# A change to a kernel

A Trainium2 kernel in raw Bass. Each change is traced through the code before it is run; then its result is given, and at the end why.

## The inputs

From the reference program:

~~~python
kernel_name = 'mk_seq_postln_d2_jaxref_r8_9ca7a5'
~~~

The reference program's inputs, by name, type and shape:

~~~text
L0_attn_x: float32 [8, 512, 128]
L0_attn_w_qkv: float32 [384, 128]
L0_attn_w_out: float32 [128, 128]
L0_attn_gamma: float32 [128]
L0_attn_beta: float32 [128]
L0_ffn_keys: float32 [16, 128]
L0_ffn_w1: float32 [16, 512, 128]
L0_ffn_b1: float32 [16, 512]
L0_ffn_w2: float32 [16, 128, 512]
L0_ffn_b2: float32 [16, 128]
L0_ffn_rw: float32 [16, 128]
L0_ffn_rb: float32 [16]
L1_attn_W_write: float32 [128, 128]
L1_attn_W_read: float32 [128, 128]
L1_attn_decay: float32 []
L1_attn_log_alpha: float32 []
L1_ffn_Wr: float32 [128, 8]
L1_ffn_Wg: float32 [8, 128, 512]
L1_ffn_Wu: float32 [8, 128, 512]
L1_ffn_Wd: float32 [8, 512, 128]
~~~

## The kernel

This version passes the check below. Parts that the changes do not touch are left out, as marked.

~~~python
from contextlib import ExitStack
import concourse.bass as bass
from concourse import mybir
F32 = mybir.dt.float32
BF16 = mybir.dt.bfloat16
U32 = mybir.dt.uint32
I32 = mybir.dt.int32
ALU = mybir.AluOpType
ACT = mybir.ActivationFunctionType
AX = mybir.AxisListType.X
P = 128
D = 128
B, L = 8, 512
T = L // P
NT = B * T
H, HD = 16, 8
HALF = 16
G = 4
WIN = [0, 96, 192, 288, 384]
# ... lines 20 to 26 stand in the diff
S2 = TILE // P
HID = 512
NC_H = HID // P
CH = 512
E0, K0 = 16, 4
E1, K1 = 8, 2
REGION = B * L + TILE
# ... lines 34 to 43 left out
WD_AT = 2 * E1 * HID
SCALE = float(HD) ** -0.5
# ... lines 46 to 50 left out
C_IDENT, C_NEG, C_IOTA, C_BASE, C_NHALF, C_ROW, C_STEP = 0, 128, 130, 146, 162, 166, 167
C_NMAT, C_CAUSAL = 183, 183 + L
C_EVEN = C_CAUSAL + L
C_COLS = C_EVEN + 1
CB_IDENT, CB_TRI, CB_ONES, CB_BAND, CB_SEL = 0, 128, 256, 384, 896
CB_COLS = CB_SEL + H * P
# ... lines 57 to 60 left out
LOOK = 2
class Chain:
    def __init__(self, eng, sem, base=0):
        self.eng, self.sem, self.base, self.n = eng, sem, base, 0
    def link(self, ins):
        ins.then_inc(self.sem, 1)
        self.n += 1
        self.eng.wait_ge(self.sem, self.base + self.n)
        return ins
# ... lines 70 to 75 left out
def bc(ap, axis, n):
    ap = ap.unsqueeze(axis)
    shape = list(ap.shape)
    shape[axis] = n
    return ap.to_broadcast(shape)
def program(nc, x_in, w_all, wq_s, wk_s, wv_t, wo_t, gamma, beta, keys_t, rw_t, rb, b1, b2,
            w_write, w_read_t, decay, log_alpha, wr, const, const_b, out):
    ctx = ExitStack()
    with ctx:
        scope = ctx
        def sb(name, shape, dt=F32):
            return scope.enter_context(nc.sbuf_tensor(name, shape, dt))
# ... lines 88 to 93 left out
        ident = cf[:, C_IDENT:C_IDENT + P]
# ... lines 95 to 138 left out
        x1f = sb("x1f", [P, T, D])
# ... lines 140 to 173 left out
        wo = sb("wo", [P, P])
# ... lines 175 to 177 left out
        rstd = sb("rstd", [P, T])
        xh = sb("xh", [P, T, D])
        xn_t = sb("xn_t", [P, L])
# ... lines 181 to 195 stand in the diff
        w1_lo = sb("w1_lo", [P, 3 * E1 * HID], BF16)
        scope = ExitStack()
        xt = sb("xt", [P, RING, 2, TILE], BF16)
# ... lines 199 to 214 left out
        x2_t = sb("x2_t", [P, L + 1])
        vv = sb("vv", [P, T, D])
        pm = [sb(f"pm{e}", [P, L - e * P]) for e in range(T)]
# ... lines 218 to 224 left out
        w_hi, w_lo = [w0_hi, w1_hi], [w0_lo, w1_lo]
        s_bank = [pb("s0"), pb("s1")]
        t_bank = [pb("t0"), pb("t1")]
# ... lines 228 to 239 stand in the diff
        tiles = [max_tiles(E0, K0), max_tiles(E1, K1)]
        experts = [E0, E1]
        top = [K0, K1]
        xs = [nc.dram_tensor(f"xs{n}", [experts[n] * REGION, XW], BF16).ap() for n in range(2)]
# ... lines 244 to 251 stand in the diff
         to_init) = [
# ... lines 253 to 260 stand in the diff
                "to_init").split()]
        def pair_of(name):
            return [sem(name + "0"), sem(name + "1")]
# ... lines 264 to 274 left out
        scattered1 = pair_of("scattered1_")
        o_stored = pair_of("o_stored")
# ... lines 277 to 282 stand in the diff
        def experts_of(eng, n, first, count):
            which = {nc.tensor: mybir.EngineType.PE, nc.scalar: mybir.EngineType.Activation}[eng]
# ... lines 285 to 301 left out
        def over_attention(eng, body, ch=None, steps=0):
# ... lines 303 to 320 left out
        def _(sp):
            for dst, src in [(xres[:, 0:T, :], x_tiles[:, 0:T, :]), (cf[:, 0:C_NMAT], const[:, 0:C_NMAT]),
# ... lines 323 to 329 left out
                sp.dma_start(dst, src).then_inc(loaded, 16)
            for dst, src in [(xres[:, T:NT, :], x_tiles[:, T:NT, :]), (wo[:, :], wo_t), (b1_sb[:, :], b1),
                             (wr_sb[:, :], wr), (cf[:, C_NMAT:C_COLS], const[:, C_NMAT:C_COLS])]:
                sp.dma_start(dst, src).then_inc(loaded_later, 16)
# ... lines 334 to 348 left out
            def expert_tiles(n):
# ... lines 350 to 363 left out
                def group(g):
                    back = 0 if type(g) is int and g == 0 else LOOK
                    rows = rows_of(RING * g - back, RING + back)
                    for u in range(RING):
# ... lines 368 to 373 left out
                        before = g if u >= LOOK else g - 1
                        slot = (u - LOOK) % RING
                        if not (type(before) is int and before == 0):
                            sp.wait_ge(y_stored[n][slot], 16 * S2 * before)
# ... lines 378 to 416 left out
        def _(pool):
            def rows_from(n):
                k_n = top[n]
                for par in range(2):
                    ins = pool.iota(x1p[:, par, :, 0:k_n, 2 * D:XW].bitcast(I32), [[P * k_n, T], [1, k_n]],
# ... lines 422 to 429 stand in the diff
            pool.memset(b2t[:, :], 0.0)
            pool.memset(tail_rows[:, :, 0:2 * D], 0.0)
# ... lines 432 to 438 stand in the diff
                pool.tensor_tensor(rstd[:, :], ve[:, :], nhalf, ALU.pow).then_inc(rstd_ready, 1)
            def low_of(win, w, g):
                pool.wait_ge(exp_done, G * win + g + 1)
                width = 4 * NQ[w]
                pool.tensor_tensor(prob_lo[:, g, 0:width], prob[:, g % 2, 0:width], prob_hi[:, g, 0:width],
                                   ALU.subtract).then_inc(low_odd, 1)
            def body(b, i, par, prev, nxt, nxt2):
                for w in range(NW):
                    low_of(b * NW + w, w, 1)
                    if prev == 2 and w > 0:
# ... lines 449 to 455 left out
                    low_of(b * NW + w, w, 3)
                    if prev == 2 and w > 0:
                        scatter(0, par, w - 1, range(K0 // 2, K0))
                    if w == 1 and prev:
                        rstd_of_y(b)
                    if w == 3 and prev:
                        low_rows(0, b - 1, 1 - par)
                    if w < CPB_0:
                        pool.wait_ge(hi_done, CPB_0 * b + w + 1)
                        at = (b * CPB_0 + w) * CH
                        pool.tensor_tensor(w0_lo[:, bass.ds(at, CH)], w_raw[:, w % 2, :],
                                           w0_hi[:, bass.ds(at, CH)], ALU.subtract).then_inc(lo_done, 1)
            def rstd_of_y(count):
                pool.wait_ge(var2_ready, count)
                pool.tensor_tensor(rstd2[:, :], ve2[:, :], nhalf, ALU.pow).then_inc(rstd2_ready, 1)
            def scatter(n, par, t, ks):
                for k in ks:
                    at = t * top[n] + k
# ... lines 474 to 476 left out
            def low_rows(n, b, par):
                pool.wait_ge(x1_high, B * n + b + 1)
                pool.tensor_tensor(x1p[:, par, :, 0, D:2 * D], x1f[:, :, :],
                                   x1p[:, par, :, 0, 0:D], ALU.subtract).then_inc(x1_low, 1)
# ... lines 481 to 489 left out
            def low_weights(b, i, par, k):
                c = CPB_1 * b + k
                pool.wait_ge(hi_done, CHUNKS_0 + c + 1)
                pool.tensor_tensor(w1_lo[:, bass.ds(c * CH, CH)], w_raw[:, (par * CPB_1 + k) % 2, :],
                                   w1_hi[:, bass.ds(c * CH, CH)], ALU.subtract).then_inc(lo_done, 1)
# ... lines 495 to 504 left out
            def store_tiles(n):
                def group(g):
                    for u in range(RING):
# ... lines 508 to 510 left out
                        for s in range(S2):
                            pool.indirect_dma_start(
                                out=yt[n][:, :], out_offset=bass.IndirectOffsetOnAxis(to_now[:, u, s:s + 1], 0),
                                in_=ysb[:, u, s, :], in_offset=None, bounds_check=B * L * top[n] - 1,
# ... lines 515 to 529 left out
            pool.memset(x2_t[:, 0:1], 0.0).then_inc(init_done, 1)
            rows_from(1).then_inc(to_init, 1)
            rstd_of_y(B + 1)
            over_batches(pool, linear_body)
            store_tiles(1)
            over_batches(pool, final_body)
# ... lines 536 to 541 stand in the diff
            dve.scalar_tensor_tensor(out=g_route[:, :], in0=keys_sb[:, 0, :], scalar=2.0, in1=keys_sb[:, 1, :],
                                     op0=ALU.mult, op1=ALU.add)
            dve.wait_ge(routes_ready, 1)
            ch.link(dve.tensor_tensor(c_route[:, :], rb_sb[:, :], rt_lg[:, 0, :], ALU.subtract))
            dve.tensor_reduce(fours[:, :], ident[:, RING:P].rearrange("p (a b) -> p a b", b=RING)[:, :, 0], AX.X, ALU.add)
            dve.tensor_copy(b2t[0:E0, :], b2_raw[0:E0, :])
            ch.link(dve.tensor_copy(b2_hi[32:32 + E0, :], b2_raw[32:32 + E0, :]))
            ch.link(dve.tensor_tensor(b2t[32:32 + E0, :], b2_raw[32:32 + E0, :], b2_hi[32:32 + E0, :], ALU.subtract))
            def stats(src, st, m, v, ready):
                for t in range(T):
                    ins = dve.bn_stats(st[:, t, :], src(t))
                ch.link(ins)
# ... lines 554 to 556 left out
                ch.link(ins)
# ... lines 558 to 560 left out
            def prep_xhat(b):
                dve.wait_ge(rstd_ready, b + 1)
                dve.wait_ge(xhat_turned, b)
                for t in range(T):
                    ins = dve.tensor_scalar(xh[:, t, :], xres[:, b * T + t, :], mv[:, t, 0:1], rstd[:, t:t + 1],
                                            ALU.subtract, ALU.mult)
                ins.then_inc(xhat_ready, 1)
            def prep_stack(b, par, j):
                dve.wait_ge(half_ready, 2 * G * b + j + 1)
                dst = (qst if j < G else kst)[:, par, j % G, :]
                dve.scalar_tensor_tensor(out=dst, in0=hi16[:, j % 2, :], scalar=neg_low[:, j // G:j // G + 1],
                                         in1=proj[STACK_BANK[j]][:, :], op0=ALU.mult,
                                         op1=ALU.add).then_inc(stack_ready, 1)
            def value_low(b, par):
                for part, (bank, ws) in enumerate(((proj[1], range(0, 4)), (proj[0], range(4, 5)))):
# ... lines 576 to 584 stand in the diff
                dve.tensor_reduce(nm[:, 4 * i:4 * i + 4], s_bank[i % 2][:, :].rearrange("p (t k) -> p t k", t=4),
                                  AX.X, ALU.max, negate=True).then_inc(max_done, 1)
            def prob_low(win, w, g):
                dve.wait_ge(exp_done, G * win + g + 1)
                width = 4 * NQ[w]
                dve.tensor_tensor(prob_lo[:, g, 0:width], prob[:, g % 2, 0:width], prob_hi[:, g, 0:width],
                                  ALU.subtract).then_inc(low_even, 1)
            def split_max(win):
# ... lines 593 to 606 stand in the diff
                    ch.link(dve.tensor_tensor(lg[:, :, :], lg_ps, bc(c_route[:, :], 1, T), ALU.add))
                else:
                    ch.link(dve.tensor_copy(lg[:, :, 0:E1], rt_lg[:, :, 0:E1]))
            def choose(n):
# ... lines 611 to 615 left out
                ch.link(ins)
# ... lines 617 to 619 left out
                ch.link(ins)
                dve.tensor_tensor(dtop[:, :, 0:k_n], mx8[:, :, 0:k_n], mx8[:, :, 0:1].to_broadcast([P, T, k_n]),
                                  ALU.subtract).then_inc(d_ready[n], 1)
                ch.link(dve.tensor_copy(idf[:, :, 0:k_n], ix8[:, :, 0:k_n]))
            def mark(n):
                e_n, k_n = experts[n], top[n]
                mk, oh = mask[:, :, 0:e_n], oneh[:, :, 0:k_n, 0:e_n]
                for k in range(k_n):
                    ins = dve.tensor_tensor(oh[:, :, k, :], bc(iota_e[:, 0:e_n], 1, T),
                                            idf[:, :, k:k + 1].to_broadcast([P, T, e_n]), ALU.is_equal)
                ch.link(ins)
                with nc.allow_low_precision(reason="the sums are 0 or 1"):
                    dve.tensor_reduce(mk, oh.rearrange("p t k e -> p t e k"), AX.X, ALU.add).then_inc(mask_ready[n], 1)
            def take_ranks(n, b, ranks):
                e_n = experts[n]
                dve.wait_ge(rank_ready[n], b + 1)
                dve.tensor_tensor(r2[:, :, 0:e_n], ranks[:, :, 0:e_n], bc(base_e[:, 0:e_n], 1, T),
                                  ALU.add).then_inc(rank_used[n], 1)
# ... lines 638 to 662 left out
            def tile_table(n):
# ... lines 664 to 682 left out
                dve.scalar_tensor_tensor(out=tile_e[:, 5:6], in0=tile_e[:, 2:3], scalar=tile_e[:, 3:4],
                                         in1=cnt[:, 0:1], op0=ALU.mult, op1=ALU.add).then_inc(table_ready[n], 1)
# ... lines 685 to 687 left out
                dve.tensor_copy(table[0:1, TILES:TILES + 1], xbank[0:1, 2 * P:2 * P + 1]).then_inc(table_kept[n], 1)
            def expert_tiles(n):
                def group(g):
                    ch = Chain(dve, tile_step[n], 2 * RING * g)
                    for u in range(RING):
# ... lines 693 to 699 left out
                        if n == 0:
                            for half in range(2):
# ... lines 702 to 704 left out
                                dve.tensor_tensor(h_lo[:, par, c, :], act_out[:, par, c, :], h_hi[:, par, c, :],
                                                  ALU.subtract).then_inc(split_done[n], 1)
                        else:
                            for c in range(NC_H):
                                dve.wait_ge(act_done[n], NC_H * j + c + 1)
                                dve.tensor_tensor(hid[:, par, c, :], act_out[:, par, c, :], h_bank[c][:, TILE:2 * TILE],
                                                  ALU.mult).then_inc(gated, 1)
                            for half in range(2):
                                c = slice(2 * half, 2 * half + 2)
                                dve.wait_ge(gated_high, 2 * j + half + 1)
                                dve.tensor_tensor(h_lo[:, par, c, :], hid[:, par, c, :], h_hi[:, par, c, :],
                                                  ALU.subtract).then_inc(split_done[n], 1)
# ... lines 717 to 720 left out
            def combine(n, b, count, par, ks):
# ... lines 722 to 725 left out
                for k in ks:
                    for t in range(T):
                        before = xres[:, b * T + t, :] if k == 0 else y[:, t, :]
# ... lines 729 to 738 left out
            def norm_apply(count, dst, ready):
                dve.wait_ge(rstd2_ready, count)
# ... lines 741 to 749 left out
            def linear_body(b, i, par, nxt, nxt2):
# ... lines 751 to 753 left out
                for e in range(T):
# ... lines 755 to 757 left out
                    dve.tensor_tensor(pm[e][:, :], ws_bank[e % 2][:, 0:L - e * P],
                                      decay_m[:, 0:L - e * P], ALU.mult).then_inc(decayed, 1)
# ... lines 760 to 763 left out
                dve.scalar_tensor_tensor(out=y3[:, :, :].rearrange("p t d -> p (t d)"),
                                         in0=x2w[:, :, :].rearrange("p t d -> p (t d)"), scalar=2.0,
                                         in1=r_bank[:, :], op0=ALU.mult, op1=ALU.add).then_inc(y3_ready, 1)
# ... lines 767 to 774 left out
                dve.wait_ge(x1_kept, B + b)
                for t in range(T):
                    ins = dve.tensor_scalar(x1f[:, t, :], y3[:, t, :], mv3[:, t, 0:1], rstd3[:, t:t + 1],
                                            ALU.subtract, ALU.mult)
                ins.then_inc(x1_ready, 1)
# ... lines 780 to 783 left out
                take_ranks(1, b, rank_ps)
# ... lines 785 to 789 left out
            def residual(b):
                dve.wait_ge(o_ready, b + 1)
                dve.scalar_tensor_tensor(out=y[:, :, :].rearrange("p t d -> p (t d)"),
                                         in0=xres[:, bass.ds(b * T, T), :].rearrange("p t d -> p (t d)"), scalar=2.0,
                                         in1=proj[0][:, :], op0=ALU.mult, op1=ALU.add).then_inc(y_ready, 1)
            def residual_stats(b):
                dve.wait_ge(y_ready, b + 1)
                y_stats()
            def normalise(b, i, par, kept=True):
                if kept:
                    dve.wait_ge(x1_kept, b - 1)
                dve.wait_ge(scattered[par], 16 * T * K0 * i)
                next_rows(0, par)
                norm_apply(b + 1, lambda t: x1f[:, t, :], x1_ready)
            def body(b, i, par, prev, nxt, nxt2):
                for w in range(NW):
                    win = b * NW + w
                    before, after = w > 0 or prev, w < NW - 1 or nxt
# ... lines 808 to 814 left out
                    if before:
                        beside = None
                        if w == 3 and prev:
# ... lines 818 to 824 stand in the diff
                        residual(b - 1)
                    if w == 4 and prev:
                        choose(0)
                    if w == 0 and prev == 2:
# ... lines 829 to 838 left out
                    if w == 1 and prev:
# ... lines 840 to 851 left out
                    if w == 4:
                        if nxt2:
                            prep_xhat(b + 2)
                        if prev:
# ... lines 856 to 858 left out
            for j in range(2 * G):
# ... lines 860 to 870 left out
            def counted(body, steps):
                start = ch.base + ch.n
                def one(b, i, par, nxt, nxt2):
                    if nxt:
                        ch.base, ch.n = start + steps * b, 0
                    body(b, i, par, nxt, nxt2)
# ... lines 877 to 883 stand in the diff
            residual_stats(B - 1)
            normalise(B - 1, B // 2 - 1, 1)
# ... lines 886 to 889 left out
            take_ranks(0, B - 1, rk_ps)
# ... lines 891 to 894 left out
            dve.tensor_tensor(decay_m[:, :], decay_m[:, :], causal, ALU.mult).then_inc(decay_ready, 1)
            dve.wait_ge(decay_ready, 1)
            dve.wait_ge(x1_kept, B)
# ... lines 898 to 903 left out
            dve.wait_ge(x1_kept, 2 * B)
            over_batches(dve, counted(final_body, DVE_STEPS_2))
        @block.scalar
        def _(act):
            for dst, src in [(wqs[:, :], wq_s), (wks[:, :], wk_s), (cb[:, :], const_b), (wv[:, :], wv_t)]:
                act.dma_start(dst, src).then_inc(loaded_act, 16)
            act.wait_ge(loaded, 16 * LOADS)
            def prep(b):
                act.wait_ge(xhat_turned, b + 1)
                nc.scalar.activation(xn_t[:, :], proj[0][:, :], ACT.Identity, bias=gb[:, 1:2],
                                     scale=gb[:, 0:1]).then_inc(xn_ready, 1)
            def half(b, j):
                act.wait_ge(proj_ready, 2 * G * b + j + 1)
                nc.scalar.copy(hi16[:, j % 2, :], proj[STACK_BANK[j]][:, :]).then_inc(half_ready, 1)
# ... lines 918 to 933 stand in the diff
                    act.wait_ge((low_even, low_odd)[g % 2], 2 * win + 1)
                width = 4 * NQ[w]
                nc.scalar.activation(prob[:, g % 2, 0:width], t_bank[g % 2][:, 0:width], ACT.Exp, scale=SCALE)
                nc.scalar.activation(prob_hi[:, g, 0:width], t_bank[g % 2][:, 0:width], ACT.Exp,
                                     scale=SCALE).then_inc(exp_done, 1)
            def high_rows(n, b, i, par):
                act.wait_ge(x1_ready, B * n + b + 1)
                act.wait_ge((scattered, scattered1)[n][par], 16 * T * top[n] * i)
                nc.scalar.copy(x1p[:, par, :, 0, 0:D], x1f[:, :, :]).then_inc(x1_high, 1)
            def spread(n, b, par):
                act.wait_ge(x1_low, B * n + b + 1)
                for t in range(T):
                    ins = nc.scalar.copy(x1p[:, par, t, 1:top[n], 0:2 * D].bitcast(F32),
                                         bc(x1p[:, par, t, 0, 0:2 * D].bitcast(F32), 1, top[n] - 1))
                ins.then_inc(x1_spread, 1)
            def keep(b):
                nc.scalar.copy(xres[:, bass.ds(b * T, T), :], x1f[:, :, :]).then_inc(x1_kept, 1)
            def copy_x1(b):
                act.wait_ge(x1_turned, b + 1)
                nc.scalar.copy(x1_t, proj[0][:, :]).then_inc(x1_copied, 1)
            def body(b, i, par, prev, nxt, nxt2):
                for w in range(NW):
                    win = b * NW + w
                    if w == 0 and nxt:
                        prep(b + 1)
                    if w in (2, 3) and nxt:
# ... lines 960 to 967 stand in the diff
                        copy_x1(b - 1)
                        high_rows(0, b - 1, i - 1 + par, 1 - par)
                    probs(win, w, 2)
                    probs(win, w, 3)
                    if w == 4 and prev:
# ... lines 973 to 982 left out
                    if w < CPB_0:
                        act.wait_ge(raw_in[w % 2], 16 * (CPB_0 // 2 * b + w // 2 + 1))
                        nc.scalar.copy(w0_hi[:, bass.ds((b * CPB_0 + w) * CH, CH)],
# ... lines 986 to 989 left out
            def expert_tiles(n):
                def take_out(j, u, use):
                    act.wait_ge(yp_ready[n], j + 1)
                    if not (type(use) is int and use == 0):
                        act.wait_ge(y_stored[n][u], 16 * S2 * use)
                    nc.scalar.copy(ysb[:, u, :, :], y_bank[u % 2][:, 0:S2 * D].rearrange("p (s d) -> p s d", s=S2)
                                   ).then_inc(y_done[n], 1)
                def group(g):
                    es = experts_of(act, n, RING * g, RING) if n == 0 else None
                    for u in range(RING):
# ... lines 1000 to 1011 left out
                        else:
# ... lines 1013 to 1018 left out
                            if not (type(j) is int and j < 2):
                                act.wait_ge(yp_ready[n], j - 1)
                            for half in range(2):
                                c = slice(2 * half, 2 * half + 2)
                                act.wait_ge(gated, NC_H * j + 2 * half + 2)
                                nc.scalar.copy(h_hi[:, par, c, :], hid[:, par, c, :]).then_inc(gated_high, 1)
                        if not (type(j) is int and j == 0):
# ... lines 1026 to 1029 left out
            def keep_x2_turned(b):
                act.wait_ge(x2_turned, b + 1)
                nc.scalar.copy(x2_t[:, 1:L + 1], proj[1][:, :]).then_inc(x2_copied, 1)
            def linear_body(b, i, par, nxt, nxt2):
                act.wait_ge(vv_ready, b + 1)
                nc.scalar.copy(vv[:, :, :].rearrange("p t d -> p (t d)"), v_bank[:, :]).then_inc(vv_copied, 1)
                if nxt:
                    keep_x2_turned(b + 1)
                act.wait_ge(x1_turned, B + b + 1)
                nc.scalar.copy(x1_t, xbank[:, :]).then_inc(x1_copied, 1)
# ... lines 1040 to 1042 left out
                keep(b)
                for k in range(CPB_1):
                    at = par * CPB_1 + k
# ... lines 1046 to 1051 stand in the diff
            nc.scalar.activation(dlog[:, :], dexp[:, :], ACT.Ln, bias=1.0).then_inc(dlog_ready, 1)
            act.wait_ge(wc_ready, 1)
            nc.scalar.activation(wc[:, :], avbank[:, 0:D], ACT.Identity, scale=alpha[:, 0:1])
            act.wait_ge(init_done, 1)
            prep(0)
            for j in range(2 * G):
# ... lines 1058 to 1064 stand in the diff
            route(0, B - 1)
            keep(B - 1)
            act.wait_ge(dlog_ready, 1)
# ... lines 1068 to 1070 left out
            act.wait_ge(init_done, 2)
# ... lines 1072 to 1075 left out
        def _(pe):
            pe.wait_ge(loaded, 16 * LOADS)
            pe.wait_ge(keys_ready, 1)
            pe.wait_ge(init_done, 1)
            pe.matmul(rt_lg[:, 0, :], ones_f[:, :], keys2[:, :], start=True, stop=True).then_inc(routes_ready, 1)
            pe.matmul(avbank[:, 0:D], ww_sb[:, 0, :], ww_sb[:, 1, :], start=True, stop=True).then_inc(wc_ready, 1)
            def turn(b):
                pe.wait_ge(xhat_ready, b + 1)
                for t in range(T):
                    ins = pe.transpose(proj[0][:, t * P:(t + 1) * P], xh[:, t, :], ident)
                ins.then_inc(xhat_turned, 1)
            def stacks(b, j):
                if j >= 1:
                    pe.wait_ge(stack_ready, 2 * G * b + max(j - 1, 1) + (j == 4))
                src = (wqs if j < G else wks)[:, (j % G) * P:(j % G + 1) * P]
                pe.matmul(proj[STACK_BANK[j]][:, :], src, xn_t[:, :], start=True, stop=True).then_inc(proj_ready, 1)
            def values(b):
                pe.wait_ge(stack_ready, 2 * G * b + 7)
# ... lines 1094 to 1097 left out
                pe.wait_ge(stack_ready, 2 * G * b + 8)
                pe.matmul(proj[0][:, 0:P], xn_t[:, WIN[4]:WIN[4] + P], wv[:, :], start=True,
                          stop=True).then_inc(v_ready, 1)
            def scores(win, w, par, g, first=False):
                if not first or g >= 2:
                    pe.wait_ge(max_done, G * win + g - 1)
                bank, rows, at = s_bank[g % 2], slice(32 * g, 32 * g + 32), slice(WIN[w], WIN[w] + P)
                pe.matmul(bank[:, :], ident_b, band4, start=True, stop=True)
                for t in range(4):
                    ins = pe.matmul(bank[:, t * P:(t + 1) * P], qst[rows, par, t, at], kst[rows, par, t, at],
                                    start=False, stop=True, skip_group_check=True)
                ins.then_inc(s_ready, 1)
            def scores_t(win, w, par, g):
                if g >= 2:
                    pe.wait_ge(exp_done, G * win + g - 1)
                rows, nq, lo = slice(32 * g, 32 * g + 32), NQ[w], QLO[w]
                bank = t_bank[g % 2][:, 0:4 * nq].rearrange("p (t q) -> p t q", t=4)
                band = band4.rearrange("p (t q) -> p t q", t=4)[:, :, lo - WIN[w]:lo - WIN[w] + nq]
                pe.matmul(bank, ident_b, band, start=True, stop=True)
                for t in range(4):
                    pe.matmul(bank[:, t, :], kst[rows, par, t, WIN[w]:WIN[w] + P], qst[rows, par, t, lo:lo + nq],
                              start=False, stop=False, skip_group_check=True)
                for t in range(4):
                    ins = pe.matmul(bank[:, t, :], sel[:, 4 * g + t, :], nm_t[:, lo - WIN[w]:lo - WIN[w] + nq],
                                    start=False, stop=True, skip_group_check=True)
                ins.then_inc(st_ready, 1)
            def weighted(win, w, par, g):
# ... lines 1125 to 1145 stand in the diff
                for w in range(NW):
# ... lines 1147 to 1154 stand in the diff
                        after = lambda g: scores(win + 1, w + 1, par, g)
                    elif nxt:
                        pe.wait_ge(stack_ready, 2 * G * (b + 2))
                        after = lambda g: scores(win + 1, 0, 1 - par, g)
                    after(0)
                    last_of = (win - 1, (w - 1) % NW, par if w > 0 else 1 - par)
                    if before:
                        weighted(*last_of, 2)
                    after(1)
                    if before:
                        weighted(*last_of, 3)
                    if prev and w == 3:
                        logits(0, b - 1, lg_ps)
                    if prev == 2 and w == 0:
                        ranks(0, b - 2, rk_ps)
                    if w == 0 and nxt:
                        pe.wait_ge(v_copied, 2 * (b + 1))
                        turn(b + 1)
# ... lines 1173 to 1179 stand in the diff
                    scores_t(win, w, par, 0)
# ... lines 1181 to 1188 stand in the diff
                    if w == 1 and nxt:
                        stacks(b + 1, 1)
                    if w == 2 and prev:
                        if nxt:
                            pe.wait_ge(stack_ready, 2 * G * (b + 1) + 3)
                        turn_x1(0, b - 1, proj[0])
# ... lines 1195 to 1200 left out
                    if w == 1 and nxt:
                        if prev:
                            pe.wait_ge(y_ready, b)
                        stacks(b + 1, 2)
                    if w == 2 and nxt:
                        stacks(b + 1, 4)
                        if prev:
                            pe.wait_ge(x1_copied, b)
# ... lines 1209 to 1211 left out
            def turn_x1(n, b, bank):
                pe.wait_ge(x1_ready, B * n + b + 1)
                for t in range(T):
                    ins = pe.transpose(bank[:, t * P:(t + 1) * P], x1f[:, t, :], ident)
                ins.then_inc(x1_turned, 1)
            def logits(n, b, dst):
                pe.wait_ge(x1_copied, B * n + b + 1)
# ... lines 1219 to 1222 left out
            def ranks(n, b, dst):
# ... lines 1224 to 1227 left out
                dst, mk = dst[:, :, 0:e_n], mask[:, :, 0:e_n]
# ... lines 1229 to 1232 left out
                pe.matmul(dst, ones_b, bc(carry_b[n][:, :], 1, T), start=False, stop=True,
                          skip_group_check=True).then_inc(rank_ready[n], 1)
            def tile_table(n):
                pe.wait_ge(carry_ready[n], B)
                pe.wait_ge(rank_used[n], B)
                pe.matmul(xbank[:, 0:experts[n]], ones_b, carry_b[n][:, :], start=True, stop=True).then_inc(cnt_ready[n], 1)
# ... lines 1239 to 1244 left out
            def expert_tiles(n):
                def hidden_chunk(dst, w_at, e, c, u):
                    at = e * HID + (w_at + c * P)
# ... lines 1248 to 1251 left out
                def outputs(j, u, e, last):
# ... lines 1253 to 1259 left out
                    for half in range(2):
                        pe.wait_ge(split_done[n], 2 * j + half + 1)
                        for k in range(S2):
                            dst, rows = y_bank[par][:, k * D:(k + 1) * D], slice(k * P, (k + 1) * P)
                            for c in (2 * half, 2 * half + 1):
                                at = e * HID + ((W2_AT, WD_AT)[n] + c * D)
# ... lines 1266 to 1305 left out
            def linear_body(b, i, par, nxt, nxt2):
                pe.wait_ge(x2_copied, b + 1)
                for e in range(T):
# ... lines 1309 to 1315 left out
                    pe.matmul(ws_bank[e % 2][:, 0:L - e * P], x2_t[:, e * P:(e + 1) * P], x2_t[:, 1 + e * P:1 + L],
# ... lines 1317 to 1327 left out
                turn_x1(1, b, xbank)
# ... lines 1329 to 1333 left out
            for j in range(2 * G):
                stacks(0, j)
            values(0)
            for g in range(G):
                scores(0, 0, 0, g, first=True)
            pe.wait_ge(loaded_later, 16 * LOADS_LATER)
            over_attention(pe, body)
            last_of = (B * NW - 1, NW - 1, 1)
# ... lines 1342 to 1349 stand in the diff
            tile_table(0)
            expert_tiles(0)
# ... lines 1352 to 1355 left out
def constants():
# ... lines 1357 to 1360 left out
    part = row % 32 // HD
    cf[:, C_NEG] = -1.0 * (part >= 2)
    cf[:, C_NEG + 1] = -1.0 * (part % 2)
# ... lines 1364 to 1367 left out
    lag = np.arange(L)[None, :] - 1 - row[:, None]
    cf[:, C_NMAT:C_NMAT + L] = -np.maximum(lag, 0)
    cf[:, C_CAUSAL:C_CAUSAL + L] = lag >= 0
# ... lines 1371 to 1377 left out
    s = np.zeros((P, H, P), np.float32)
# ... lines 1379 to 1426 left out
~~~

## The check

Each version is built for the chip and then run in the instruction-level simulator with its race detector on. The run must end, and the outputs must be finite and agree with the reference within bounds. A version can fail by a data race, a semaphore race, a deadlock, NaN or inf, wrong values, a read of memory that it has not written, or a refusal by the build. The simulator fills memory that was never written with NaN and refuses most reads of bytes that still belong to an earlier tile.

## Change 1, to the kernel above

~~~diff
--- before.py
+++ after.py
@@ -20,7 +20,7 @@
 QLO = [0, 112, 208, 304, 400, 512]
 NW = len(WIN)
 NQ = [QLO[w + 1] - QLO[w] for w in range(NW)]
-V1 = HD + 1
+VG, VT = 9 * HD, 4 * 9 * HD
 EPS = 1e-5
 NEG = -1.0e30
 TILE = 256
@@ -181,15 +181,15 @@
         hi16 = sb("hi16", [P, 2, L], BF16)
         qst = sb("qst", [P, 2, G, L], BF16)
         kst = sb("kst", [P, 2, G, L], BF16)
-        v2 = sb("v2", [P, 2, NW, H, V1 + HD], BF16)
+        v2 = sb("v2", [P, 2, NW, 4, VT], BF16)
+        one_of = sb("one_of", [P, G * 5 * HD], BF16)
         nm = sb("nm", [P, H])
         nm_t = sb("nm_t", [P, P], BF16)
         prob = sb("prob", [P, 2, 4 * P])
         prob_hi = sb("prob_hi", [P, G, 4 * P], BF16)
         prob_lo = sb("prob_lo", [P, G, 4 * P], BF16)
-        rden = sb("rden", [P, G, 4])
-        ao = sb("ao", [P, D])
-        ao_t = sb("ao_t", [P, L])
+        rden = sb("rden", [P, P])
+        ao_t = sb("ao_t", [P, 2, L])
         scope.close()
         scope = ctx
         w1_hi = sb("w1_hi", [P, 3 * E1 * HID], BF16)
@@ -228,12 +228,11 @@
         avbank = pb("avbank")
         proj = [pb("proj0"), pb("proj1")]
         xbank = pb("xbank")
-        av = avbank[:, 0:H * V1].rearrange("p (i t v) -> p i t v", i=G, t=4)
+        num_ps, den_ps = avbank[:, 0:P], avbank[:, 384:512]
         lg_ps = avbank[:, 192:192 + T * E0].rearrange("p (t e) -> p t e", t=T)
         rk_ps = avbank[:, 320:320 + T * E0].rearrange("p (t e) -> p t e", t=T)
         rt_lg = xbank[:, 64:64 + T * E0].rearrange("p (t e) -> p t e", t=T)
         nm_ps = xbank[0:H, 256:384]
-        ao_ps = xbank[:, 384:512]
         rank_ps = xbank[:, 0:T * E0].rearrange("p (t e) -> p t e", t=T)
         h_bank, y_bank = s_bank + t_bank, [avbank, proj[0]]
         v_bank, ws_bank, r_bank = avbank, t_bank, proj[0]
@@ -244,8 +243,8 @@
         yt = [nc.dram_tensor(f"yt{n}", [B * L * top[n], D], F32).ap() for n in range(2)]
         (loaded, loaded_act, loaded_later, hi_done, lo_done, pool_step, dve_step, routes_ready, init_done, var_ready, rstd_ready, v_high, low_even, low_odd, gated, gated_high,
          xhat_ready, xhat_turned, xn_ready, proj_ready, half_ready, stack_ready, v_ready, v_copied,
-         s_ready, max_done, nm_ready, nm_split, st_ready, exp_done, av_ready, ao_ready, ao_turned,
-         ao_copied, o_ready, y_ready, var2_ready, rstd2_ready, x1_ready, x1_turned, x1_copied, x1_kept, x1_high, x1_low,
+         s_ready, max_done, nm_ready, nm_split, st_ready, exp_done, av_ready, ao_ready, v_zero,
+         o_ready, y_ready, var2_ready, rstd2_ready, x1_ready, x1_turned, x1_copied, x1_kept, x1_high, x1_low,
          stored, keys_ready, wc_ready, gamma_ready, decay_ready, expd_ready,
          y2_ready, var3_ready, rstd3_ready, x2_ready, x2_turned, x2_copied, vv_ready, vv_copied,
          ws_ready, decayed, reads_ready, y3_ready, comb_done, out_ready, yf_ready, dlog_ready, x1_spread,
@@ -253,8 +252,8 @@
             sem(n) for n in (
                 "loaded loaded_act loaded_later hi_done lo_done pool_step dve_step routes_ready init_done var_ready rstd_ready v_high low_even low_odd gated gated_high "
                 "xhat_ready xhat_turned xn_ready proj_ready half_ready stack_ready v_ready v_copied "
-                "s_ready max_done nm_ready nm_split st_ready exp_done av_ready ao_ready ao_turned "
-                "ao_copied o_ready y_ready var2_ready rstd2_ready x1_ready x1_turned x1_copied x1_kept x1_high x1_low "
+                "s_ready max_done nm_ready nm_split st_ready exp_done av_ready ao_ready v_zero "
+                "o_ready y_ready var2_ready rstd2_ready x1_ready x1_turned x1_copied x1_kept x1_high x1_low "
                 "stored keys_ready wc_ready gamma_ready decay_ready expd_ready "
                 "y2_ready var3_ready rstd3_ready x2_ready x2_turned x2_copied vv_ready vv_copied "
                 "ws_ready decayed reads_ready y3_ready comb_done out_ready yf_ready dlog_ready x1_spread "
@@ -277,6 +276,10 @@
         raw_in = [sem("raw_in0"), sem("raw_in1")]
         scattered = [sem("scattered0"), sem("scattered1")]
         x_tiles = x_in.rearrange("b (t p) d -> p (b t) d", p=P)
+        def value_at(par, w, part):
+            return v2[:, par, w, :, :].rearrange("p t (g x) -> p t g x", g=G)[:, :, :, part:part + HD]
+        def value_block(par, w, t, g, part):
+            return v2[:, par, w, t, 8 * HD * g + part:8 * HD * g + part + 4 * HD]
         def more_groups(eng, n):
             return eng.value_load(table[0:1, TILES:TILES + 1], min_val=B * L * top[n] // (RING * TILE) - 1,
                                   max_val=tiles[n] // RING - 1)
@@ -422,8 +425,7 @@
                                     base=(par - 2) * L * k_n, channel_multiplier=k_n)
                 return ins
             pool.memset(nm_t[:, :], 0.0)
-            pool.memset(prob_hi[:, :, :], 1.0)
-            pool.memset(prob_lo[:, :, :], 0.0)
+            pool.memset(one_of[:, :].rearrange("p (g x) -> p g x", g=G)[:, :, HD:5 * HD], 0.0)
             for n in range(2):
                 pool.memset(carry[n][:, :], 0.0)
                 pool.memset(carry_b[n][:, :], 0.0)
@@ -432,7 +434,7 @@
             pool.iota(tail_rows[:, :, 2 * D:XW].bitcast(I32), [[1, S2]], base=B * L * K0, channel_multiplier=S2)
             rows_from(0)
             pool.memset(ones_f[:, :], 1.0)
-            pool.memset(v2[:, :, :, :, HD:V1], 1.0).then_inc(init_done, 1)
+            pool.memset(one_of[:, :].rearrange("p (g x) -> p g x", g=G)[:, :, 0:HD], 1.0).then_inc(init_done, 1)
             pool.wait_ge(loaded, 16 * LOADS)
             def rstd_of(b):
                 pool.wait_ge(var_ready, b + 1)
@@ -536,6 +538,7 @@
         @block.vector
         def _(dve):
             ch = Chain(dve, dve_step)
+            dve.memset(v2[:, :, :, :, :].bitcast(F32), 0.0).then_inc(v_zero, 1)
             dve.wait_ge(loaded, 16 * LOADS)
             dve.wait_ge(init_done, 1)
             dve.tensor_tensor(keys2[:, :], keys_sb[:, 0, :], keys_sb[:, 0, :], ALU.mult).then_inc(keys_ready, 1)
@@ -576,9 +579,9 @@
                     dve.wait_ge(v_high, 2 * b + part + 1)
                     for w in ws:
                         at = (w % 4) * P
-                        ins = dve.tensor_tensor(v2[:, par, w, :, V1:V1 + HD],
-                                                bank[:, at:at + P].rearrange("p (h d) -> p h d", h=H),
-                                                v2[:, par, w, :, 0:HD], ALU.subtract)
+                        ins = dve.tensor_tensor(value_at(par, w, 4 * HD),
+                                                bank[:, at:at + P].rearrange("p (t g d) -> p t g d", t=4, g=G),
+                                                value_at(par, w, 0), ALU.subtract)
                     ins.then_inc(v_copied, 1)
             def max_of(win, i):
                 dve.wait_ge(s_ready, G * win + i + 1)
@@ -593,14 +596,13 @@
                 dve.wait_ge(nm_ready, win + 1)
                 ch.link(dve.tensor_copy(nm_t[0:H, :], nm_ps))
                 dve.tensor_tensor(nm_t[32:32 + H, :], nm_ps, nm_t[0:H, :], ALU.subtract).then_inc(nm_split, 1)
-            def divide(win, beside=None):
+            def divide(win, w, par, beside=None):
+                lo, hi = QLO[w], QLO[w + 1]
                 dve.wait_ge(av_ready, win + 1)
                 if beside:
                     beside()
-                ch.link(dve.reciprocal(rden[:, :, :], av[:, :, :, HD]))
-                dve.wait_ge(ao_turned, win)
-                dve.tensor_tensor(ao[:, :].rearrange("p (t i d) -> p i t d", t=4, i=G), av[:, :, :, 0:HD],
-                                  bc(rden[:, :, :], 3, HD), ALU.mult).then_inc(ao_ready, 1)
+                ch.link(dve.reciprocal(rden[:, 0:NQ[w]], den_ps[:, 0:NQ[w]]))
+                dve.tensor_tensor(ao_t[:, par, lo:hi], num_ps[:, 0:NQ[w]], rden[:, 0:NQ[w]], ALU.mult).then_inc(ao_ready, 1)
             def take_logits(n, b):
                 dve.wait_ge(lg_ready[n], b + 1)
                 if n == 0:
@@ -818,7 +820,7 @@
                             beside = lambda: take_logits(0, b - 1)
                         if w == 0 and prev == 2:
                             beside = lambda: take_ranks(0, b - 2, rk_ps)
-                        divide(win - 1, beside)
+                        divide(win - 1, (w - 1) % NW, par if w > 0 else 1 - par, beside)
                     if w == 2 and prev:
                         normalise(b - 1, i - 1 + par, 1 - par, prev == 2)
                     if w == 1 and prev:
@@ -877,7 +879,7 @@
                     assert not nxt2 or ch.n == steps, ch.n
                 return one
             over_attention(dve, body, ch, DVE_STEPS)
-            divide(B * NW - 1, lambda: take_ranks(0, B - 2, rk_ps))
+            divide(B * NW - 1, NW - 1, 1, lambda: take_ranks(0, B - 2, rk_ps))
             weigh(0, B - 2)
             place(0, B - 2, 0)
             residual(B - 1)
@@ -918,16 +920,12 @@
             def values(b, par):
                 act.wait_ge(v_ready, 2 * b + 1)
                 for w in range(4):
-                    ins = nc.scalar.copy(v2[:, par, w, :, 0:HD],
-                                         proj[1][:, w * P:w * P + P].rearrange("p (h d) -> p h d", h=H))
+                    ins = nc.scalar.copy(value_at(par, w, 0),
+                                         proj[1][:, w * P:w * P + P].rearrange("p (t g d) -> p t g d", t=4, g=G))
                 ins.then_inc(v_high, 1)
                 act.wait_ge(v_ready, 2 * b + 2)
-                nc.scalar.copy(v2[:, par, 4, :, 0:HD],
-                               proj[0][:, 0:P].rearrange("p (h d) -> p h d", h=H)).then_inc(v_high, 1)
-            def keep_turned(win, w):
-                lo, hi = QLO[w], QLO[w + 1]
-                act.wait_ge(ao_turned, win + 1)
-                nc.scalar.copy(ao_t[:, lo:hi], ao_ps[:, 0:NQ[w]]).then_inc(ao_copied, 1)
+                nc.scalar.copy(value_at(par, 4, 0),
+                               proj[0][:, 0:P].rearrange("p (t g d) -> p t g d", t=4, g=G)).then_inc(v_high, 1)
             def probs(win, w, g):
                 act.wait_ge(st_ready, G * win + g + 1)
                 if g >= 2:
@@ -960,8 +958,6 @@
                         half(b + 1, 3 * w - 3)
                     probs(win, w, 0)
                     probs(win, w, 1)
-                    if w > 0 or prev:
-                        keep_turned(win - 1, (w - 1) % NW)
                     if w in (0, 1, 3) and nxt:
                         half(b + 1, (0, 1, None, 7)[w])
                     if w == 2 and prev:
@@ -1046,6 +1042,7 @@
                     act.wait_ge(raw_in[at % 2], 16 * (CHUNKS_0 // 2 + CPB_1 * i + at // 2 + 1))
                     nc.scalar.copy(w1_hi[:, bass.ds((CPB_1 * b + k) * CH, CH)],
                                    w_raw[:, at % 2, :]).then_inc(hi_done, 1)
+            act.wait_ge(v_zero, 1)
             nc.scalar.activation(dexp[:, :], dec[:, 0:1], ACT.Exp, scale=-1.0).then_inc(gamma_ready, 1)
             nc.scalar.activation(alpha[:, :], dec[:, 1:2], ACT.Exp).then_inc(gamma_ready, 1)
             act.wait_ge(gamma_ready, 2)
@@ -1058,7 +1055,6 @@
                 half(0, j)
             values(0, 0)
             over_attention(act, body)
-            keep_turned(B * NW - 1, NW - 1)
             high_rows(0, B - 1, B // 2 - 1, 1)
             copy_x1(B - 1)
             spread(0, B - 1, 1)
@@ -1125,21 +1121,22 @@
                 if g == 0 and not (w == 0 and type(win) is int and win == 0):
                     pe.wait_ge(ao_ready, win)
                 pe.wait_ge((low_even, low_odd)[g % 2], 2 * win + g // 2 + 1)
-                for t in range(4):
-                    hi, lo = (x[:, g, t * NQ[w]:t * NQ[w] + P] for x in (prob_hi, prob_lo))
-                    v = v2[:, par, w, 4 * t + g, :]
-                    pe.matmul(av[:, g, t, :], hi, v[:, 0:V1], start=True, stop=True)
-                    pe.matmul(av[:, g, t, 0:HD], hi, v[:, V1:V1 + HD], start=False, stop=True, skip_group_check=True)
-                    ins = pe.matmul(av[:, g, t, :], lo, v[:, 0:V1], start=False, stop=True, skip_group_check=True)
+                nq = NQ[w]
+                ones = one_of[:, 4 * HD * g:4 * HD * g + 4 * HD]
+                for dst, part, x in ((num_ps, 0, prob_hi), (num_ps, 4 * HD, prob_hi), (num_ps, 0, prob_lo),
+                                     (den_ps, None, prob_hi), (den_ps, None, prob_lo)):
+                    for t in range(4):
+                        ins = pe.matmul(dst[32 * t:32 * t + 32, 0:nq],
+                                        ones if part is None else value_block(par, w, t, g, part),
+                                        x[:, g, t * nq:(t + 1) * nq],
+                                        start=g == 0 and x is prob_hi and part != 4 * HD, stop=True,
+                                        skip_group_check=True, tile_position=(0, 32 * t))
                 if g == G - 1:
                     ins.then_inc(av_ready, 1)
-            def turn_out(win):
-                pe.wait_ge(ao_ready, win + 1)
-                pe.transpose(ao_ps, ao[:, :], ident).then_inc(ao_turned, 1)
-            def project_out(b):
-                pe.wait_ge(ao_copied, NW * (b + 1))
+            def project_out(b, par):
+                pe.wait_ge(ao_ready, NW * (b + 1))
                 for t in range(T):
-                    ins = pe.matmul(proj[0][:, t * P:(t + 1) * P], ao_t[:, t * P:(t + 1) * P], wo[:, :],
+                    ins = pe.matmul(proj[0][:, t * P:(t + 1) * P], ao_t[:, par, t * P:(t + 1) * P], wo[:, :],
                                     start=True, stop=True)
                 ins.then_inc(o_ready, 1)
             def body(b, i, par, prev, nxt, nxt2):
@@ -1147,8 +1144,6 @@
                     win = b * NW + w
                     before = w > 0 or prev
                     pe.wait_ge(max_done, G * (win + 1))
-                    if not (type(b) is int and win < 2):
-                        pe.wait_ge(ao_copied, win - 1)
                     pe.transpose(nm_ps, nm[:, :], ident).then_inc(nm_ready, 1)
                     after = lambda g: None
                     if w < NW - 1:
@@ -1173,7 +1168,7 @@
                     if w == 1 and prev:
                         if nxt:
                             pe.wait_ge(xn_ready, b + 2)
-                        project_out(b - 1)
+                        project_out(b - 1, 1 - par)
                     if w in (2, 3) and nxt:
                         stacks(b + 1, 3 * w - 3)
                     pe.wait_ge(nm_split, win + 1)
@@ -1181,8 +1176,6 @@
                     after(2)
                     scores_t(win, w, par, 1)
                     after(3)
-                    if before:
-                        turn_out(win - 1)
                     if w == 0 and nxt:
                         pe.wait_ge(xn_ready, b + 2)
                         stacks(b + 1, 0)
@@ -1342,8 +1335,7 @@
             weighted(*last_of, 2)
             weighted(*last_of, 3)
             ranks(0, B - 2, rk_ps)
-            turn_out(B * NW - 1)
-            project_out(B - 1)
+            project_out(B - 1, 1)
             turn_x1(0, B - 1, proj[0])
             logits(0, B - 1, lg_ps)
             ranks(0, B - 1, rk_ps)
~~~

### Trace

1. The hunks in order.
 - Constants: `V1` goes; `VG = 72` and `VT = 288` come.
 - SBUF: `v2` becomes `[P, 2, NW, 4, 288]` bf16. `one_of` `[P, 160]` is new, `rden` is `[P, P]`, `ao` is gone, and `ao_t` gains a parity dimension.
 - PSUM: `av` and `ao_ps` go. `num_ps` is `avbank` columns 0:128 and `den_ps` is columns 384:512 of the same bank.
 - Semaphores: `ao_turned` and `ao_copied` go, `v_zero` comes.
 - Helpers: `value_at` and `value_block`.
 - Pool: the memsets of `prob_hi`, `prob_lo` and the ones column go; two on `one_of` come.
 - Vector: zeroing of `v2`; `value_low` and `divide` are rewritten, and its two calls pass `w` and a parity.
 - Scalar: `values` is rewritten, `keep_turned` and its calls are removed, and `wait_ge(v_zero, 1)` is added.
 - Tensor: `weighted` is rewritten, `turn_out` is removed, `project_out` gets a parity, and the `ao_copied` wait before the `nm` transpose is removed.

2. Do the value blocks select the right columns? `value_at` writes 8 columns at `72g + part`; `value_block` reads 32 columns from `64g + part`. For g=0, part 0, the read is 0:32 with values at 0:8. For g=1 it is 64:96 with values at 72:80. For g=3 it is 192:224 with values at 216:224. With part 32 the reads are 32:64, 96:128, 160:192 and 224:256, with values at 32:40, 104:112, 176:184 and 248:256. No other head's values enter a block, so each block holds one head at offset 8g. The output row is `32t + 8g + d`, channel `(4t+g)*8 + d`, the same order as the old `(t i d)`.

3. `one_of`: the ones lie at `40g : 40g+8` and the read is `32g : 32g+32`. That gives 0:8 in 0:32, 40:48 in 32:64, 80:88 in 64:96 and 120:128 in 96:128. Each has offset 8g. The zero columns `40g+8 : 40g+40` cover everything else read.

4. Are the zeros there before the first read? The vector queue's first instruction, `dve.memset(v2[...].bitcast(F32), 0.0).then_inc(v_zero, 1)`, covers all 11520 elements per partition, an even count. The scalar queue runs `act.wait_ge(v_zero, 1)` before `values(0, 0)`. `value_low` follows `v_high`, which is later still. The final `one_of` memset increments `init_done`, which the tensor queue awaits at its start. Each Q7 core takes its share of the Pool instructions in turn, so the earlier zero memset is finished too.

5. Do the removed `prob` memsets leave unwritten reads? The widths `NQ` are 112, 96, 96, 96, 112. The old stationary slice ran `t*NQ[w] + P`, past the window. The new one is `t*nq:(t+1)*nq`, up to 448 at most, exactly the width `4 * NQ[w]` that `probs` writes. No leftover column is read.

6. Operand legality: the stationary is [128, 32], the moving operand [128, nq], and the output starts at partition 32t with `tile_position=(0, 32 * t)`, which agrees. `divide` reads one PSUM tensor per instruction (`den_ps`, then `num_ps` with `rden` in SBUF). Columns 0:112 and 384:496 miss `lg_ps` 192:256 and `rk_ps` 320:384.

7. Accumulation flags, run by hand for one window. `start=g == 0 and x is prob_hi and part != 4 * HD`. For g=0 the loop gives:
 - `num_ps`, part 0, `prob_hi`: start true for each t. Quadrant t's bits in `avbank` are cleared, then set on columns 0:nq.
 - `num_ps`, part 32, `prob_hi`: start false, adds.
 - `num_ps`, part 0, `prob_lo`: start false, adds.
 - `den_ps`, part None, `prob_hi`: `None != 32`, so start is true for each t.
 - `den_ps`, `prob_lo`: start false, adds.

8. What does the fourth entry do to the numerator? The Trainium skill's PSUM page states that a first-flag matmul clears the written-bits of the whole 2 KiB bank on every 32-partition quadrant it writes, leaving the data. `den_ps` and `num_ps` are in the same bank, and the output `dst[32*t:32*t+32]` is the same quadrant. After g=0 the numerator data stand, but their bits are clear.

9. g=1: the first matmul into `num_ps` has start false. Its bits are clear, so it overwrites columns 0:nq on all 32 rows of each quadrant. Its stationary block is nonzero only at offsets 8:16, so rows 0:8 of every quadrant become 0. The bits are now set. The later entries of g=1, 2 and 3 add, because no further start occurs. `den_ps` keeps all four groups, since nothing clears after its own start.

10. Could something restore g=0? `divide` waits for `av_ready`, incremented only at `g == G - 1`, and then reads. No read of `num_ps` comes between g=0 and g=1. The result for heads 0, 4, 8 and 12 (g=0, each t) is 0 divided by a positive denominator, so 0. `ao_t` rows 0:8, 32:40, 64:72 and 96:104 are zero in every window and batch. `project_out` passes this to `proj[0]` and `y`, where a quarter of the attention channels is missing. The values are finite and wrong, and routing follows from them.

11. Does an earlier stop intervene? `weighted` at g=0 waits `ao_ready >= win`, that is `divide(win-1)` completed, before overwriting `avbank`. For `logits` at w=3, the vector queue runs `beside()`, with its `lg_ready` wait, before reading `den_ps`, so no two engines meet in that bank there.

12. `nm_ps` without the `ao_copied` wait: the other occupant of `xbank` in this loop was `ao_ps`, now gone. The previous `nm_ps` reads ended at `nm_split`, which the tensor queue awaited as `win + 1` in the previous window.

13. `ao_t` reuse: `project_out(b-1)` in body b, w=1 waits `ao_ready >= 5b`, matching the divides of windows 0 to 5b-1. Writes into that parity return in body b+1, w=1, after the vector queue's `residual(b-1)` waited `o_ready >= b`. The tail uses parity 1 for batch 7, and both sides agree.

14. Deadlock: one `ao_ready` increment per window remains, and every wait on the removed semaphores is gone. `divide` still has one `ch.link`, so the asserted step count is unchanged.

15. Space: `v2` grows 5440 to 23040 bytes, `one_of` adds 320, `rden` 256 to 512 adds 256, `ao` frees 512, and `ao_t` adds 2048. That is about 19.7 KB more in the scope that closes before the expert buffers. The total cannot be formed because the allocations are partly left out, and the later overlay is likewise not visible.

16. Weighing: the second start in `avbank` is certain in every window on every schedule and gives zeros for four heads without any error. The printed lines show no race, hang or unwritten read before it. The unseen space total is the remaining doubt. The forecast is finite outputs that disagree with the reference.

Verdict before the run: it gives wrong values (chance of passing: 6 in 100).

### Result

The version failed with a data race.

~~~text
RaceCondition: Single-core race (core 0)
WRITE(x1f) without proper synchronization with prior op READ(x1f) which is Activation instruction #528, but this WRITE is only synchronized with Activation instructions through #523.
Prior Instruction I-6690 : ACT TensorCopy out=[dt.float32@xres_set+3072:[[4096, 128], [1, 512]]] in=[dt.float32@x1f_set:[[512, 128], [1, 512]]]  update:S[x1_kept]++1
Current Instruction I-4062 : DVE TensorScalarPtr wait:S[rstd2_ready]>=8 out=[dt.float32@x1f_set:[[512, 128], [1, 128]]] in=[dt.float32@y_set:[[512, 128], [1, 128]], dt.float32@mv2_set:[[8, 128], [1, 1]], dt.float32@rstd2_set:[[4, 128], [1, 1]]] op0=AluOpType.subtract reverse0=False op1=AluOpType.mult reverse1=False apply_transpose=False is_tensor_scalar_addr=False is_scalar_tensor_tensor=False is_tensor_tensor_scan=False negate_second_output=False 
~~~

## Trying a fix

The message sets the vector write of `x1f` in the last `normalise`, waiting `rstd2_ready` >= 8, against Activation instruction #528. Its output `xres+3072` is 6 * 512, so it is `keep(6)`, which reads `x1f`. The write is ordered only after #523. `normalise(7)` waits `x1_kept >= b - 1`, or 6, but `keep(6)` makes the seventh increment. Formerly the scalar queue ran `keep_turned(B * NW - 1, NW - 1)` after the body; `ao_copied`, `project_out`, `o_ready` and `residual` carried that order to the vector queue. Removing `keep_turned` cut it. The repair needs a direct wait for `b` keeps; correcting `normalise` avoids a new semaphore. The denominator's start, found in steps 8 to 10, is a second fault that this stop can hide: its flag must be false too.

~~~diff
--- before.py
+++ after.py
@@ -800,5 +800,5 @@
             def normalise(b, i, par, kept=True):
                 if kept:
-                    dve.wait_ge(x1_kept, b - 1)
+                    dve.wait_ge(x1_kept, b)
                 dve.wait_ge(scattered[par], 16 * T * K0 * i)
                 next_rows(0, par)
@@ -1130,5 +1130,5 @@
                                         ones if part is None else value_block(par, w, t, g, part),
                                         x[:, g, t * nq:(t + 1) * nq],
-                                        start=g == 0 and x is prob_hi and part != 4 * HD, stop=True,
+                                        start=g == 0 and x is prob_hi and part == 0, stop=True,
                                         skip_group_check=True, tile_position=(0, 32 * t))
                 if g == G - 1:
~~~

The seventh keep precedes the tail on the scalar queue and, as in the passing kernel, should need nothing after the last `normalise`, so no deadlock is expected. The numerator's g=0 start clears the bank's bits in each quadrant, so the first `den_ps` matmul overwrites and all later ones add. Other orders once carried by `ao_copied` in left-out lines, and the larger overlaid scope, remain the risk. A pass is more likely than not. Chance of passing: 72 in 100.

The patched version passed the check.

The run confirms that the two edits together pass; neither was tested alone, nor was the patched version run on a chip. `wait_ge(x1_kept, b)` cures the race with direct order. The raised wait also applies to the calls of `normalise` in the loop, and the place of `keep` there is left out. The forecast about deadlock rested on a guess at that place, and it held. `part == 0` keeps the change's layout.

## Why change 1 failed

Engines are ordered only through semaphores; the message applies that rule, and the skill's architecture page states it. Before the change the pair was protected by a chain: the last `keep_turned`, behind `keep(6)` on the in-order scalar queue, brought `ao_copied` to 40, `project_out` waited for 40, and `residual(7)` waited `o_ready >= 8`. Now `project_out` waits on `ao_ready`, which the vector engine increments itself.

The second fault follows the skill's PSUM page. A start clears the written-bits of the whole bank in each quadrant that it writes, and a later matmul without a start overwrites where the bit is clear. One start per quadrant, the numerator's first, is therefore enough for both sums.

A chip has the same hole in the order: a late copy would put batch 7's rows into batch 6 of `xres`. Whether timing ever exposes it was not run.

The trace in hindsight. Step 14 holds but is too narrow: "every wait on the removed semaphores is gone" settled only deadlock. It did not ask what `ao_copied` had ordered besides `ao_t`. Step 13 checked `ao_t` alone, and step 16 then found no race, where the run reports one. Step 15 also miscounts `rden`: `[P, G, 4]` in float32 is 64 bytes per partition, so it grows by 448 bytes and the total by about 19.9 KB, which does not bear on the race.

The printed wait `b - 1` at b = 7, the `keep` that reads `x1f`, and the deleted tail `keep_turned` were enough to raise the suspicion. The place of `keep` in the scalar loop body is left out, so it took the message to show that no other order covers `keep(6)`.

Steps 7 to 10 found a second fault. The race report came first, so the effect of that fault was never run by itself. The patched version lacks it, since `part == 0` leaves one start per quadrant, but its pass does not show what the old flag alone would have done. The step 16 ranking of what would stop the run was wrong, though the flag arithmetic stands.

To carry over. When a change deletes a cross-engine handshake, list everything earlier on the signalling queue that it also ordered. Then recount the remaining explicit waits for buffers the diff never names, in the loop's tail above all.
